# A change to a kernel

A Trainium2 kernel in raw Bass. Each change is traced through the code before it is run; then its result is given, and at the end why.

## The inputs

The reference program's inputs, by name, type and shape:

~~~text
L0_attn_x: float32 [2, 2048, 256]
L0_attn_Wq: float32 [256, 256]
L0_attn_bq: float32 [256]
L0_attn_Wk: float32 [256, 256]
L0_attn_bk: float32 [256]
L0_attn_Wv: float32 [256, 256]
L0_attn_bv: float32 [256]
L0_attn_Wo: float32 [256, 256]
L0_attn_bo: float32 [256]
L0_ffn_w1: float32 [8, 256, 128]
L0_ffn_b1: float32 [8, 128]
L0_ffn_w2: float32 [8, 128, 256]
L0_ffn_b2: float32 [8, 256]
L0_ffn_centroids: float32 [8, 256]
L0_ffn_w_route: float32 [8, 256]
L0_c: float32 [2, 256]
L0_wmod: float32 [256, 1536]
~~~

## The kernel

This version passes the check below. Parts that the changes do not touch are left out, as marked.

~~~python
import math
import concourse.bass as bass
from concourse import mybir
from contextlib import ExitStack
F32 = mybir.dt.float32
F32R = mybir.dt.float32r
ALU = mybir.AluOpType
ACT = mybir.ActivationFunctionType
AXX = mybir.AxisListType.X
P = 128
LN_EPS = 1e-5
DEN_EPS = 1e-6
NORM_EPS2 = 1e-24
GATE_MIN = 0.25
class Unit:
    def __init__(self, it, h, n_units, per_batch):
        self.it, self.h, self.n_units, self.per_batch = it, h, n_units, per_batch
    def plus(self, d):
        k = self.h + d
        return Unit(self.it + k // 2 if k // 2 else self.it, k % 2, self.n_units, self.per_batch)
    def __bool__(self):
        return not isinstance(self.it, int) or 0 <= 2 * self.it + self.h < self.n_units
    def nth(self, i):
        return isinstance(self.it, int) and 2 * self.it + self.h == i
    def count(self, n=1, c=0):
        return self.it * (2 * n) + (self.h * n + c)
    def tile(self, t):
        return self.it * 4 + (2 * self.h + t)
    def batch(self):
        return self.it // (self.per_batch // 2)
def wait(eng, sem, value):
    if isinstance(value, int) and value <= 0:
# ... lines 33 to 39 stand in the diff
    NE, _, HID = w1.shape
    NC = E // P
    NT = S // P
    NU = NT // 2
    UPB = NU // B
    D = 16
    NH = E // D
    assert NC == 2 and HID == P and NE == 8 and B == 2 and UPB % 2 == 0 and NU >= 8
    NP = NE // 2
    ctx = ExitStack()
    with ctx:
        def sb(name, shape, dt=F32):
            return ctx.enter_context(nc.sbuf_tensor(name, shape, dt))
        def sem(name):
            return ctx.enter_context(nc.semaphore(name))
        def unit(u):
            return Unit(u // 2, u % 2, NU, UPB)
        def pipeline(eng, step, start, loop_from, loop_to, stop=NU):
            for u in range(start, loop_from):
                step(unit(u))
            with eng.Fori(loop_from // 2, loop_to // 2) as it:
                for h in range(2):
                    step(Unit(it, h, NU, UPB))
            for u in range(loop_to, stop):
                step(unit(u))
# ... lines 65 to 67 left out
        ones_r = sb("ones_r", [P, P], F32R)
        ones_f = ones_r[:, :].bitcast(F32)
# ... lines 70 to 72 left out
        c_sb = sb("c_sb", [P, NC, B])
        c_exp = sb("c_exp", [P, NC, B])
        c_den = sb("c_den", [P, NC, B])
        c_rec = sb("c_rec", [P, NC, B])
        c_silu = sb("c_silu", [P, NC, B])
        early = sb("early", [P, NC * 6 * E])
        wmod_sb = early[:, :].rearrange("p (c n) -> p c n", c=NC)
# ... lines 80 to 83 left out
        mod_col = sb("mod_col", [P, 4, B])
        mod_row = sb("mod_row", [P, B, 5, E])
# ... lines 86 to 89 left out
        wqkv_hi, wqkv_lo = (setup_r[:, i * n_qkv:(i + 1) * n_qkv].rearrange("p (c n) -> p c n", c=NC) for i in range(2))
        wqkv_raw = q_sb[:, 0:NC * 3, :].rearrange("p (c k) e -> p c (k e)", c=NC)
        m_hi = sb("m_hi", [P, B, NC, E], F32R)
        m_lo = sb("m_lo", [P, B, NC, E], F32R)
# ... lines 94 to 98 left out
        bqk_raw, bo_raw = setup_f[0:33, 0:2 * E], setup_f[0:B, 2 * E:3 * E]
        b2_raw = setup_f[0:NE, 3 * E:4 * E]
        mod_of = setup_f[0:B, 4 * E:8 * E].rearrange("b (k e) -> b k e", k=4)
        ga_bo = hid_g[0:B, 0, 0, :]
        bqk_t = setup_r[0:33, 2 * n_qkv:2 * n_qkv + 2 * E]
        b2_t = setup_r[0:NE, 2 * n_qkv + 2 * E:2 * n_qkv + 3 * E]
        gate_sign, gate_abs, gate_size = (q_sb[0:B, 8 + 2 * k:10 + 2 * k, :] for k in range(3))
        bqk_r = sb("bqk_r", [P, 2 * E], F32R)
        cols_sb = sb("cols_sb", [P, NC * 2 * NE + NC + NE])
        route_raw = cols_sb[:, 0:NC * 2 * NE].rearrange("p (c n) -> p c n", c=NC)
        bv_sb = cols_sb[:, NC * 2 * NE:NC * 2 * NE + NC]
        b1_sb = cols_sb[:, NC * 2 * NE + NC:]
# ... lines 111 to 119 left out
        b2_r = sb("b2_r", [P, E], F32R)
        route_r = sb("route_r", [P, NC, 4 * NE], F32R)
        cent_sq = sb("cent_sq", [P, NC, NE])
# ... lines 123 to 132 left out
        tr_hi = sb("tr_hi", [P, 2, NC, 2 * P], F32R)
        tr_lo = sb("tr_lo", [P, 2, NC, 2 * P], F32R)
# ... lines 135 to 139 left out
        k_sum = sb("k_sum", [P, B, E])
        kv_acc = sb("kv_acc", [P, B, NC, 64])
        ksum_row = sb("ksum_row", [P, B, E])
# ... lines 143 to 155 left out
        bank = [ctx.enter_context(nc.psum_tensor(f"bank{i}", [P, 512], F32)) for i in range(8)]
        chunks = "p (c n) -> p c n"
        mod_dram = nc.dram_tensor("mod_dram", (B, 5, E), F32, kind="Internal").ap()
        g_dram = nc.dram_tensor("g_dram", (2, NE, 2 * P), F32, kind="Internal").ap()
        xn = bank[7][:, :].rearrange("p (t e) -> p t e", t=2)
        lgT = bank[1][0:4 * NE, 0:2 * P]
        lg = bank[1][:, 2 * P:2 * P + 8 * NE].rearrange("p (t k) -> p t k", t=2)
# ... lines 163 to 176 stand in the diff
        cent_done = sem("cent_done"); cent_n2_ready = sem("cent_n2_ready"); cent_ready = sem("cent_ready")
        cent_sq_ready = sem("cent_sq_ready"); route_step = sem("route_step"); route_ready = sem("route_ready")
        b2_split = sem("b2_split"); b2_ready = sem("b2_ready")
        w_hi_done = sem("w_hi_done"); w_ready = sem("w_ready")
        a_bo = sem("a_bo")
        bqk_step = sem("bqk_step"); bqk_ready = sem("bqk_ready")
        a_st = sem("a_st"); a_eps = sem("a_eps"); a_stats = sem("a_stats"); a_pow = sem("a_pow"); a_rstd = sem("a_rstd")
        a_xn = sem("a_xn"); a_tp = sem("a_tp"); a_hf = sem("a_hf"); a_hi = sem("a_hi"); a_lo = sem("a_lo")
        a_qk = sem("a_qk"); a_v = sem("a_v"); a_exp = sem("a_exp"); a_vs = sem("a_vs"); a_neg = sem("a_neg")
        a_fm = sem("a_fm"); a_kst = sem("a_kst"); a_kv = sem("a_kv"); a_acc = sem("a_acc")
        f_ksum = sem("f_ksum"); f_ksrow = sem("f_ksrow"); f_step = sem("f_step"); f_kvm = sem("f_kvm")
        f_m = sem("f_m"); f_m_read = sem("f_m_read"); f_ready = sem("f_ready")
        o_prod = sem("o_prod"); o_den = sem("o_den"); o_z = sem("o_z"); o_qz = sem("o_qz"); o_tp = sem("o_tp")
        o_hi = sem("o_hi"); o_lo = sem("o_lo"); o_y = sem("o_y"); o_x1 = sem("o_x1")
        e_st = sem("e_st"); e_stats = sem("e_stats"); e_eps = sem("e_eps"); e_pow = sem("e_pow")
        e_rstd = sem("e_rstd"); e_xn = sem("e_xn"); e_xc = sem("e_xc")
        e_h = sem("e_h"); e_sq = sem("e_sq"); e_n2 = sem("e_n2"); e_rn = sem("e_rn")
        e_tp = sem("e_tp"); e_hi = sem("e_hi"); e_lo = sem("e_lo")
        e_route = sem("e_route"); e_lgn = sem("e_lgn"); e_gstep = sem("e_gstep"); e_cos = sem("e_cos"); e_logit = sem("e_logit"); e_gnat = sem("e_gnat")
        e_top = sem("e_top"); e_shift = sem("e_shift"); e_gexp = sem("e_gexp"); e_gT = sem("e_gT"); e_gThi = sem("e_gThi"); e_gThi2 = sem("e_gThi2"); e_gTr = sem("e_gTr")
        g_put = sem("g_put"); g_got = [sem(f"g_got{p}") for p in range(NP)]
        e_f1 = sem("e_f1"); e_gelu = sem("e_gelu"); e_mul = sem("e_mul")
        e_hhi = sem("e_hhi"); e_hlo = sem("e_hlo"); e_hlo_v = sem("e_hlo_v")
        e_f2 = sem("e_f2"); e_yg = sem("e_yg"); e_y = sem("e_y")
        last_f2 = sem("last_f2"); last_scaled = sem("last_scaled"); last_y = sem("last_y")
        met_v = sem("met_v"); met_g = sem("met_g"); met_s = sem("met_s")
# ... lines 203 to 206 left out
        def lo_made(u, p):
            if p < 0:
                u, p = u.plus(-1), p + NP
            if u.nth(NU - 1) or u.nth(NU - 2):
                return e_hlo_v, u.count(NP, p + 1) - NP * (NU - 2)
            return e_hlo, u.count(NP, p + 1)
        def sums(u, t):
            return bank[7 * t][:, 0:E] if u.nth(NU - 1) else bank[6][:, t * E:(t + 1) * E]
        def kv_bank(u):
            return bank[2] if u.nth(NU - 1) else bank[6 + u.h]
# ... lines 217 to 221 left out
        def _(sp):
            def load_x(it, h):
                t = it * 4 + 2 * h
                wait(sp, x_in[h], it * 16)
                sp.dma_start(x_sb[:, bass.ds(t, 2), :], x_tiles[:, bass.ds(t, 2), :]).then_inc(x_in[h], 16)
            x_tiles = x.rearrange("(t p) e -> p t e", p=P)
            out_tiles = out.rearrange("(t p) e -> p t e", p=P)
            def load_wmod(k):
                cols_k = slice(k * 2 * E, (k + 1) * 2 * E)
# ... lines 231 to 237 stand in the diff
            load_x(1, 0)
            load_x(1, 1)
            sp.dma_start(w1_raw[:, 0, :, :], w1[:, 0:P, :].rearrange("e p j -> p e j")).then_inc(d_w, 16)
# ... lines 241 to 252 stand in the diff
                wait(sp, e_y, u.count(1, 1))
                sp.dma_start(out_tiles[:, bass.ds(u.tile(0), 2), :],
                             x_sb[:, bass.ds(u.tile(0), 2), :]).then_inc(y_out[u.h], 16)
            def put_gates(u):
                wait(sp, e_gT, u.count(1, 1))
                sp.dma_start(g_dram[u.h, :, :], gT_f[0:NE, u.h, :]).then_inc(g_put, 16)
            def spread_gates(u, p):
                if p == 0:
                    wait(sp, g_put, u.count(16, 16))
                wait(sp, e_mul, u.count(NP, p + 1 - NP))
                sp.dma_start(g_bc[:, p, :, :], g_dram[u.h, 2 * p:2 * p + 2, :].partition_broadcast(P))\
# ... lines 264 to 274 left out
            pipeline(sp, step_e, -1, 2, NU - 2)
            for t in range(2):
                sp.wait_ge(last_y, t + 1)
                sp.dma_start(out_tiles[:, NT - 2 + t, :], x_sb[:, NT - 2 + t, :]).then_inc(y_out[1], 16)
            sp.wait_ge(y_out[0], 16 * (NU // 2))
            sp.wait_ge(y_out[1], 16 * (NU // 2 + 1))
        @block.gpsimd
        def _(pool):
            gp = nc.gpsimd
            gp.memset(ident[:, :], 0.0).then_inc(const_step, 1)
            gp.memset(head_mask[:, :], 1.0).then_inc(const_step, 1)
            gp.memset(minus_half[:, :], -0.5)
            gp.memset(euler[:, :], math.e)
            pool.wait_ge(const_step, 2)
            gp.affine_select(out=ident[:, :], in_=ident[:, :], compare_op=ALU.not_equal, fill=1.0,
                             base=0, pattern=[[-1, P]], channel_multiplier=1).then_inc(const_step, 1)
            heads = head_mask[:, :].rearrange("p (h d) -> p h d", d=D)
            gp.affine_select(out=heads, in_=heads, compare_op=ALU.is_ge, fill=0.0,
                             base=0, pattern=[[-D, P // D], [0, D]], channel_multiplier=1).then_inc(const_step, 1)
            pool.wait_ge(const_step, 4)
            gp.affine_select(out=heads, in_=heads, compare_op=ALU.is_ge, fill=0.0,
                             base=D - 1, pattern=[[D, P // D], [0, D]], channel_multiplier=-1)\
              .then_inc(const_ready, 1)
            gp.memset(k_sum[:, :, :], 0.0).then_inc(a_kst, 1)
            def make_rstd(u, eps, power, done):
                h = u.h
                gp.tensor_scalar(neg_mean[:, h, :], mv[:, h, :, 0], -1.0, None, ALU.mult)
                gp.tensor_scalar(var_eps[:, h, :], mv[:, h, :, 1], LN_EPS, None, ALU.add).then_inc(eps, 1)
                wait(pool, eps, u.count(1, 1))
                gp.tensor_tensor(rstd[:, h, :], var_eps[:, h, :], minus_half[:, 0:2], ALU.pow).then_inc(power, 1)
                wait(pool, power, u.count(1, 1))
                gp.tensor_tensor(neg_mr[:, h, :], neg_mean[:, h, :], rstd[:, h, :], ALU.mult).then_inc(done, 1)
# ... lines 307 to 310 left out
            def split_lo(u):
# ... lines 312 to 314 left out
                gp.tensor_tensor(tr_lo[:, h, :, :], tr_f[:, h, :, :], tr_hi[:, h, :, :].bitcast(F32), ALU.subtract)\
                  .then_inc(a_lo, 1)
            def add_ksum(u):
                b = u.batch()
                for t in range(2):
                    wait(pool, a_fm, u.count(2, t + 1))
                    wait_alone(pool, met_g, a_kst, u.count(2, t + 1))
                    add = gp.tensor_tensor(k_sum[:, b, :], k_sum[:, b, :], k_sb[:, u.h, t, :], ALU.add)
                    add.then_inc(a_kst, 1)
            def add_bo(u):
                wait_alone(pool, met_g, a_xn, u.count(1, 1))
                xt = x_sb[:, bass.ds(u.tile(0), 2), :]
                gp.tensor_tensor(xt, xt, of_batch(mod_row[:, :, 4, :], u.batch()).to_broadcast([P, 2, E]), ALU.add)\
                  .then_inc(a_bo, 1)
            def step_a(u):
                if u.plus(2):
                    rstd_a(u.plus(2))
                if u.plus(1):
                    split_lo(u.plus(1))
                if u.plus(-1):
                    add_ksum(u.plus(-1))
                if u.nth(2):
# ... lines 337 to 356 stand in the diff
                    pool.wait_ge(f_ksrow, 1)
                if u.nth(5):
                    pool.wait_ge(f_ksrow, B)
                wait_alone(pool, met_g, o_z, u.count(1, 0))
                q4 = q_sb[:, bass.ds(u.tile(0), 2), :].rearrange("p t (h d) -> p t h d", d=D)
                ks = of_batch(ksum_row, u.batch()).rearrange("p o (h d) -> p o h d", d=D).to_broadcast([P, 2, NH, D])
                gp.tensor_tensor(prod[:, :, 0:D].rearrange("p (t h) d -> p t h d", t=2), q4, ks, ALU.mult)\
                  .then_inc(o_prod, 1)
            def make_qz(u):
# ... lines 366 to 370 left out
                gp.tensor_tensor(n4, q4, z4, ALU.mult).then_inc(o_qz, 1)
            def rstd_e(u):
                wait(pool, e_stats, u.count(1, 1))
                if u.nth(0):
# ... lines 375 to 377 left out
            def norm_e(u):
                wait(pool, e_lgn, u.count(1, -1))
                wait_alone(pool, met_g, e_sq, u.count(2, 2))
                gp.tensor_scalar(h_n2[:, u.h, :], h_n2[:, u.h, :], NORM_EPS2, None, ALU.max).then_inc(e_n2, 1)
                wait(pool, e_n2, u.count(1, 1))
                gp.tensor_tensor(h_rn[:, u.h, :], h_n2[:, u.h, :], minus_half[:, 0:2], ALU.pow)\
                  .then_inc(e_rn, 1)
            def lo_e(u, p):
                if u.nth(NU - 1) or u.nth(NU - 2):
# ... lines 387 to 389 left out
                gp.tensor_tensor(hid_lo[:, p, :, :], hid_g[:, p % 2, :, :], hid_hi[:, p, :, :].bitcast(F32),
                                 ALU.subtract).then_inc(e_hlo, 1)
            def exp_gates(u):
                wait(pool, e_top, u.count(1, 1))
                gp.tensor_tensor(second_by[:, :], top[:, :, 1], top[:, :, 0], ALU.subtract).then_inc(e_shift, 1)
                wait(pool, e_shift, u.count(1, 1))
                gp.tensor_tensor(g_second[:, :], euler[:, :], second_by[:, :], ALU.pow).then_inc(e_gexp, 1)
            def add_experts(u):
                wait_alone(pool, met_g, e_yg, u.count(1, 1))
                xt = x_sb[:, bass.ds(u.tile(0), 2), :]
                gp.tensor_tensor(xt, xt, y_g[:, :, :], ALU.add).then_inc(e_y, 1)
            def lo_gates(u):
                if not u.plus(-1) or u.nth(NU - 1):
# ... lines 403 to 408 left out
                gp.tensor_tensor(gT_r[32:32 + NE, u.h, :], gT_f[0:NE, u.h, :], gT_r[0:NE, u.h, :].bitcast(F32),
                                 ALU.subtract).then_inc(e_gTr, 1)
            def step_e(u):
# ... lines 412 to 434 left out
                if u.nth(-1):
                    for j in (3, 2, 1):
                        add_bo(unit(NU - j))
            def normalise_centroids():
                pool.wait_ge(cent_n2_ready, 1)
                gp.tensor_tensor(cent_rn[:, :], cent_n2[:, :], minus_half[:, :], ALU.pow).then_inc(cent_ready, 1)
            step_a(u0)
            step_a(unit(1))
            step_a(unit(2))
            normalise_centroids()
            pipeline(gp, step_a, 3, 4, NU - 4, NU - 2)
            pool.wait_ge(f_ksrow, 1)
            gp.memset(prod[:, :, D:D + 1], DEN_EPS)
            make_prod(u0)
            step_a(unit(NU - 2))
            make_qz(u0)
            make_prod(unit(1))
            make_qz(unit(1))
            step_a(unit(NU - 1))
            rstd_e(u0)
# ... lines 455 to 457 left out
            make_prod(unit(3))
            add_bo(unit(NU - 4))
            norm_e(u0)
            rstd_e(unit(1))
            pipeline(gp, step_e, -1, 2, NU - 6)
        @block.scalar
# ... lines 464 to 473 stand in the diff
            def normalise(u):
                wait(act, a_rstd, u.count(1, 1))
                wait(act, a_tp, u.count(1, -1))
                for t in range(2):
                    last = ac.activation(nat[:, u.h, t, :], x_sb[:, u.tile(t), :], ACT.Identity,
                                         bias=neg_mr[:, u.h, t:t + 1], scale=rstd[:, u.h, t:t + 1])
                last.then_inc(a_xn, 1)
            def modulate(u, b):
# ... lines 482 to 484 left out
                for c in range(NC):
                    last = ac.activation(tr_f[:, u.h, c, :], tp[:, c, :], ACT.Identity,
                                         bias=of_batch(mod_col[:, c, :], b), scale=of_batch(mod_col[:, 2 + c, :], b))
                last.then_inc(a_hf, 1)
            def negative_part(u, t):
                wait(act, a_qk, u.count(2, t + 1))
                ac.activation(e_sb[:, t, :], bank[2 + t][:, :], ACT.Relu, scale=-1.0).then_inc(a_neg, 1)
            def exp_qk(u, t):
                wait(act, a_neg, u.count(2, t + 1))
                ac.activation(e_sb[:, t, :], e_sb[:, t, :], ACT.Exp, scale=-1.0).then_inc(a_exp, 1)
            def keep_v(u):
                wait(act, a_v, u.count(1, 1))
                wait(act, a_kv, u.count(1, -1))
                ac.activation(v_sb[:, u.h, :, :].rearrange("p t e -> p (t e)"), bank[4 + u.h][:, :], ACT.Copy)\
                  .then_inc(a_vs, 1)
            def step_a(u):
                negative_part(u, 0)
                if u.plus(1):
                    modulate(u.plus(1), u.plus(1).batch())
                exp_qk(u, 0)
                negative_part(u, 1)
                exp_qk(u, 1)
                if u.plus(2):
                    normalise(u.plus(2))
                if not u.nth(NU - 1):
# ... lines 510 to 518 stand in the diff
            def hi_o(u):
                wait(act, o_tp, u.count(1, 1))
                wait(act, o_y, u.count(1, 0))
                ac.activation(qz_hi[:, :, :].rearrange("p c n -> p (c n)"), bank[0][:, :], ACT.Copy).then_inc(o_hi, 1)
            def normalise_e(u):
                wait(act, e_rstd, u.count(1, 1))
                if u.nth(0):
                    act.wait_ge(a_acc, NU - 1)
                wait(act, e_h, u.count(1, 0))
                for t in range(2):
                    last = ac.activation(xn[:, t, :], x_sb[:, u.tile(t), :], ACT.Identity,
                                         bias=neg_mr[:, u.h, t:t + 1], scale=rstd[:, u.h, t:t + 1])
                last.then_inc(e_xn, 1)
            def square(u):
                wait(act, e_h, u.count(1, 1))
                wait(act, e_rn, u.count(1, -1))
                for t in range(2):
                    wait(act, e_sq, u.count(2, t))
                    ac.activation(sq[:, :], nat[:, u.h, t, :], ACT.Square,
                                  accum_out=h_n2[:, u.h, t:t + 1]).then_inc(e_sq, 1)
            def hi_e(u):
                wait(act, e_tp, u.count(1, 1))
                wait(act, e_f1, u.count(NP, -NP))
                ac.activation(tr_hi[:, u.h, :, :].rearrange("p c n -> p (c n)"), bank[0][:, :], ACT.Copy)\
                  .then_inc(e_hi, 1)
            def keep_gates(u):
                wait(act, e_gT, u.count(1, 1))
                wait(act, e_f2, u.count(NP, 1 - 2 * NP))
                ac.activation(gT_r[0:NE, u.h, :], gT_f[0:NE, u.h, :], ACT.Copy).then_inc(e_gThi, 1)
                ac.activation(gT_r[64:64 + NE, u.h, :], gT_f[0:NE, u.h, :], ACT.Copy).then_inc(e_gThi2, 1)
            def gelu(u, p):
                wait(act, e_f1, u.count(NP, p + 1))
                for j in range(2):
                    e = 2 * p + j
                    half = bank[2 + p][:, 2 * P * j:2 * P * (j + 1)]
                    last = ac.activation(half, half, ACT.Gelu, bias=b1_sb[:, e:e + 1])
                last.then_inc(e_gelu, 1)
            def hi_hid(u, p):
                wait(act, e_mul, u.count(NP, p + 1))
                wait(act, e_f2, u.count(NP, p + 1 - NP))
                ac.activation(hid_hi[:, p, :, :].rearrange("p j n -> p (j n)"),
                              hid_g[:, p % 2, :, :].rearrange("p j n -> p (j n)"), ACT.Copy).then_inc(e_hhi, 1)
# ... lines 561 to 584 left out
            pipeline(ac, step_a, 0, 2, NU - 4, NU - 1)
            hi_o(u0)
            step_a(unit(NU - 1))
            hi_o(unit(1))
            keep_v(unit(NU - 1))
            normalise_e(u0)
            square(u0)
            hi_e(u0)
            pipeline(ac, step_e, -1, 2, NU - 4)
        @block.tensor
        def _(pe):
            te = nc.tensor
            def mm3(out_ap, l_hi, l_lo, r_hi, r_lo, start, stop, shared=False):
                te.matmul(out_ap, l_hi, r_hi, start=start, stop=False, skip_group_check=shared)
                te.matmul(out_ap, l_hi, r_lo, start=False, stop=False, skip_group_check=shared)
                return te.matmul(out_ap, l_lo, r_hi, start=False, stop=stop, skip_group_check=shared)
            def transposes(of, to):
                dst = to[:, :].rearrange(chunks, c=NC)
                for c in range(NC):
                    for t in range(2):
                        last = te.transpose(dst[:, c, t * P:(t + 1) * P], of[:, t, c * P:(c + 1) * P],
                                            ident[:, :])
                return last
            def tp_a(u):
                wait(pe, a_xn, u.count(1, 1))
                wait(pe, a_hf, u.count(1, -1))
                if u.nth(NU - 2):
                    pe.wait_ge(f_ksrow, 1)
                if u.nth(NU - 1):
                    pe.wait_ge(f_m_read, 1)
                transposes(nat[:, u.h, :, :], bank[u.h]).then_inc(a_tp, 1)
            def qk(u, t):
                h = u.h
                if t == 0:
# ... lines 619 to 629 stand in the diff
                if u.nth(1):
                    pe.wait_ge(cent_n2_ready, 1)
                for t in range(2):
                    tok = slice(t * P, (t + 1) * P)
                    for c in range(NC):
                        last = mm3(bank[4 + h][:, t * E:(t + 1) * E], tr_hi[:, h, c, tok], tr_lo[:, h, c, tok],
                                   wqkv_hi[:, c, 2 * E:3 * E], wqkv_lo[:, c, 2 * E:3 * E], c == 0, c == NC - 1)
                last.then_inc(a_v, 1)
            def kv(u):
                h = u.h
# ... lines 640 to 647 stand in the diff
                            f = slice(c * P + half, c * P + half + 64)
                            last = te.matmul(kv_bank(u)[half:half + 64, c * 64:(c + 1) * 64], v_sb[:, h, t, f],
                                             k_sb[:, h, t, f], start=(t == 0), stop=(t == 1))
# ... lines 651 to 663 stand in the diff
                for c in range(NC):
                    last = te.matmul(bank[5][:, k * B:(k + 1) * B], wmod_sb[:, c, k * P:(k + 1) * P],
                                     c_silu[:, c, :], start=(c == 0), stop=(c == NC - 1))
# ... lines 667 to 689 stand in the diff
            def make_m(b, to):
                pe.wait_ge(f_kvm, b + 1)
                for c in range(NC):
                    last = te.matmul(to[:, c * E:(c + 1) * E], kv_m[:, c, :], wo_sb[:, c, :], start=True, stop=True)
                last.then_inc(f_m, 1)
            pe.wait_ge(a_hf, NU - 3)
            sum_k(0, bank[0][:, 0:E])
            step_a(unit(NU - 3))
            pe.wait_ge(d_wo, 16)
# ... lines 699 to 705 left out
            def attend(u):
                b = u.batch()
                wait(pe, o_lo, u.count(1, 1))
                for t in range(2):
                    tok = slice(t * P, (t + 1) * P)
                    to = bank[0][:, t * E:(t + 1) * E]
                    for c in range(NC):
                        last = mm3(to, qz_hi[:, c, tok], qz_lo[:, c, tok], m_hi[:, b, c, :], m_lo[:, b, c, :],
# ... lines 714 to 720 left out
            def route(u):
# ... lines 722 to 724 left out
                for c in range(NC):
                    for k, part in enumerate((tr_hi, tr_lo)):
                        last = te.matmul(lgT, route_r[:, c, :], part[:, h, c, :],
                                         start=(c == 0 and k == 0), stop=(c == NC - 1 and k == 1))
                last.then_inc(e_route, 1)
            def first(u, p):
                h = u.h
                wait(pe, e_mul, u.count(NP, p + 1 - NP))
                if u.nth(0) and p == 0:
                    pe.wait_ge(a_acc, NU + 1)
                if u.nth(0) and p == 2:
                    pe.wait_ge(f_m_read, B)
                for j in range(2):
                    e = 2 * p + j
                    to = bank[2 + p][:, 2 * P * j:2 * P * (j + 1)]
                    for c in range(NC):
                        last = mm3(to, w1_hi[:, c, e, :], w1_lo[:, c, e, :], tr_hi[:, h, c, :], tr_lo[:, h, c, :],
                                   c == 0, c == NC - 1)
                last.then_inc(e_f1, 1)
            def second(u, p):
                wait(pe, *lo_made(u, p))
                if u.nth(0) and p == 0:
                    pe.wait_ge(f_ready, B)
                    pe.wait_ge(b2_ready, 1)
                if p == 0:
                    wait(pe, e_gTr, u.count(1, 1))
                    wait(pe, e_gThi2, u.count(1, 1))
                    if not u.nth(NU - 1):
                        wait(pe, e_yg, u.count(1, 0))
                for t in range(2):
                    tok = slice(t * P, (t + 1) * P)
                    to = sums(u, t)
                    if p == 0:
                        te.matmul(to, gT_r[:, u.h, tok], b2_r[:, :], start=(t == 0 or u.nth(NU - 1)), stop=False, skip_group_check=True)
                    for j in range(2):
                        e = 2 * p + j
                        last = mm3(to, hid_hi[:, p, j, tok], hid_lo[:, p, j, tok], w2_hi[:, e, :],
                                   w2_lo[:, e, :], False, p == NP - 1 and j == 1, True)
                last.then_inc(e_f2, 1)
            def second_at_end():
                p = NP - 1
                pe.wait_ge(e_hhi, NU * NP)
                for t in range(2):
                    for j in range(2):
                        for w2_part in (w2_hi, w2_lo):
                            te.matmul(sums(unit(NU - 1), t), hid_hi[:, p, j, t * P:(t + 1) * P],
                                      w2_part[:, 2 * p + j, :], start=False, stop=False, skip_group_check=True)
                wait(pe, *lo_made(unit(NU - 1), p))
                for t in range(2):
                    for j in range(2):
                        last = te.matmul(sums(unit(NU - 1), t), hid_lo[:, p, j, t * P:(t + 1) * P],
                                         w2_hi[:, 2 * p + j, :], start=False, stop=(j == 1), skip_group_check=True)
                    last.then_inc(last_f2, 1)
            def step_e(u):
                if u and not u.nth(0):
# ... lines 780 to 782 left out
                if u and not u.nth(0):
                    first(u, 1)
                if u.nth(-1):
# ... lines 786 to 790 left out
                if u.nth(-1):
# ... lines 792 to 806 left out
            step_a(unit(NU - 2))
            qk(unit(NU - 1), 0)
            tp_o(u0)
            qk(unit(NU - 1), 1)
            pe.wait_ge(f_ready, 1)
            attend(u0)
# ... lines 813 to 818 left out
            tp_e(u0)
            pe.wait_ge(w_ready, NU)
            pe.wait_ge(route_ready, 1)
            route(u0)
            pipeline(te, step_e, -1, 2, NU - 4)
# ... lines 824 to 826 left out
        def _(dve):
            ve = nc.vector
            TT = ve.tensor_tensor
            for rows in (bqk_r[:, :], b2_r[:, :], gT_r[:, :, :], g_nat[:, :, :]):
                last = ve.memset(rows.bitcast(F32), 0.0)
            last.then_inc(zero_rows, 1)
            ve.memset(ones_r[:, :].bitcast(F32), 1.0).then_inc(ones_ready, 1)
# ... lines 834 to 845 left out
            def stats_a(u):
                stats_of(u, lambda: dve.wait_ge(x_in[u.h], (u.it + 1) * 16), a_st, a_stats, a_rstd)
            u0 = unit(0)
            stats_a(u0)
            dve.wait_ge(c_exp_ready, 1)
            ve.tensor_scalar(c_den[:, :, :], c_exp[:, :, :], 1.0, None, ALU.add).then_inc(silu_step, 1)
            dve.wait_ge(silu_step, 1)
# ... lines 853 to 859 stand in the diff
            ve.tensor_scalar(mod_col[:, 2:4, :], mc[:, 2:4, :], 1.0, None, ALU.add).then_inc(modcol_ready, 1)
            def split_a(u):
                h = u.h
# ... lines 863 to 868 stand in the diff
            last.then_inc(qkv_ready, 1)
# ... lines 870 to 875 stand in the diff
                ve.tensor_copy(b2_r[0:NE, :], b2_raw)
                ve.tensor_copy(b2_r[32:32 + NE, :], b2_raw)
                ve.tensor_copy(b2_t, b2_raw).then_inc(b2_split, 1)
                dve.wait_ge(b2_split, 1)
                TT(b2_r[64:64 + NE, :], b2_raw, b2_t.bitcast(F32), ALU.subtract).then_inc(b2_ready, 1)
            def clip_centroids():
                dve.wait_ge(cent_done, 1)
                ve.tensor_scalar(cent_n2[:, :], bank[5][:, 0:NE], NORM_EPS2, None, ALU.max).then_inc(cent_n2_ready, 1)
            def split_route():
                n = 2 * NE
                dve.wait_ge(cent_ready, 1)
                TT(route_raw[:, :, 0:NE], route_raw[:, :, 0:NE],
                   cent_rn[:, :].rearrange("p (o e) -> p o e", o=1).to_broadcast([P, NC, NE]), ALU.mult)\
                    .then_inc(route_step, 1)
                dve.wait_ge(route_step, 1)
                ve.tensor_copy(route_r[:, :, 0:n], route_raw).then_inc(route_step, 1)
# ... lines 892 to 917 stand in the diff
                wait(dve, a_exp, u.count(2, t + 1))
                if t == 0:
                    wait(dve, a_kv, u.count(1, -1))
                    wait(dve, a_kst, u.count(2, -1))
                ve.scalar_tensor_tensor(q_sb[:, u.tile(t), :], bank[2 + t][:, 0:E], 1.0, e_sb[:, t, 0:E],
                                        ALU.add, ALU.max)
                ve.scalar_tensor_tensor(k_sb[:, h, t, :], bank[2 + t][:, E:2 * E], 1.0, e_sb[:, t, E:2 * E],
                                        ALU.add, ALU.max).then_inc(a_fm, 1)
            def add_kv(u):
# ... lines 927 to 930 left out
                TT(acc, acc, kv_bank(u)[:, 0:P], ALU.add).then_inc(a_acc, 1)
            def split_weights(u):
                i = u.count(1, 0)
                if isinstance(i, int):
                    dve.wait_ge(d_w, 48)
                src = w_raw[:, bass.ds(i, 1), :]
                hi = w_hi[:, bass.ds(i, 1), :]
                ve.tensor_copy(hi, src).then_inc(w_hi_done, 1)
                wait(dve, w_hi_done, u.count(1, 1))
                TT(w_lo[:, bass.ds(i, 1), :], src, hi.bitcast(F32), ALU.subtract).then_inc(w_ready, 1)
            def step_a(u):
                if u.plus(-2):
                    add_kv(u.plus(-2))
                if not u.nth(0) and not u.nth(1):
                    split_weights(u)
                if u.plus(1):
                    split_a(u.plus(1))
                feature_map(u, 0)
                feature_map(u, 1)
                if u.nth(0) or u.nth(1):
                    split_weights(u)
                if u.nth(3):
                    split_b2()
                    split_route()
                if u.plus(3):
# ... lines 956 to 964 stand in the diff
                dve.wait_ge(f_ksrow, b + 1)
                dve.wait_ge(a_acc, UPB * (b + 1) + 1)
                wait(dve, f_m, b)
                for c in range(NC):
                    for half in HALVES:
                        rows = slice(half, half + 64)
                        last = ve.scalar_tensor_tensor(kv_b[rows, c, :],
                                                       ksum_row[rows, b, c * P + half:c * P + half + 64],
                                                       bv_sb[rows, c:c + 1], kv_acc[rows, b, c, :], ALU.mult, ALU.add)
                last.then_inc(f_step, 1)
                dve.wait_ge(f_step, 2 * b + 1)
                for half in HALVES:
                    rows = slice(half, half + 64)
                    mask = head_mask[rows, half:half + 64].rearrange("p (o n) -> p o n", o=1).to_broadcast([64, NC, 64])
                    last = TT(kv_m[rows, :, half:half + 64], kv_b[rows, :, :], mask, ALU.mult)
                last.then_inc(f_kvm, 1)
            def split_m(b, product):
                dve.wait_ge(f_m, b + 1)
                for c in range(NC):
                    last = TT(m_f[:, c, :], product[:, c * E:(c + 1) * E], mod_row[:, b, 0, :], ALU.mult)
# ... lines 985 to 990 left out
            def denominators(u):
                wait(dve, o_prod, u.count(1, 1))
                wait(dve, o_qz, u.count(1, 0))
                ve.tensor_reduce(den[:, :, :].rearrange("p t h -> p (t h)"), prod, axis=AXX, op=ALU.add).then_inc(o_den, 1)
# ... lines 995 to 1000 left out
            def add_attention(u):
                wait(dve, o_y, u.count(1, 1))
                if u.nth(0):
                    dve.wait_ge(a_bo, NU - 4)
                if u.nth(NU - 4):
                    dve.wait_ge(a_bo, NU)
                xt = x_sb[:, bass.ds(u.tile(0), 2), :]
                TT(xt, xt, bank[0][:, :].rearrange("p (t e) -> p t e", t=2), ALU.add).then_inc(o_x1, 1)
            def stats_e(u):
                def x_ready():
                    if u.nth(0):
# ... lines 1012 to 1014 left out
            def modulate_e(u):
                h, b = u.h, u.batch()
                if u.nth(0):
# ... lines 1018 to 1020 left out
                shift_b, cb = (of_batch(mod_row[:, :, k, :], b).to_broadcast([P, 2, E]) for k in (1, 2))
                TT(xn, xn, cb, ALU.mult).then_inc(e_xc, 1)
# ... lines 1023 to 1025 left out
                TT(nat[:, h, :, :], xn, shift_b, ALU.add).then_inc(e_h, 1)
            def lo_e(u):
                h = u.h
                wait(dve, e_hi, u.count(1, 1))
                TT(tr_lo[:, h, :, :].rearrange("p c n -> p (c n)"), bank[0][:, :],
                   tr_hi[:, h, :, :].rearrange("p c n -> p (c n)").bitcast(F32), ALU.subtract).then_inc(e_lo, 1)
            def gate(u, p):
# ... lines 1033 to 1036 left out
                TT(hid_g[:, s, :, :].rearrange("p j n -> p (j n)"), bank[2 + p][:, :],
                   g_bc[:, p, :, :].rearrange("p j n -> p (j n)"), ALU.mult).then_inc(e_mul, 1)
# ... lines 1039 to 1044 left out
            def gates_a(u):
# ... lines 1046 to 1053 left out
                TT(cos, cos, h_rn[:, u.h, :].rearrange("p (t k e) -> p t k e", k=1, e=1).to_broadcast([P, 2, 2, NE]),
                   ALU.mult).then_inc(e_cos, 1)
                wait(dve, e_cos, u.count(1, 1))
                ve.tensor_reduce(logit, lg.rearrange("p t (k e) -> p t e k", e=NE), axis=AXX, op=ALU.add)\
# ... lines 1058 to 1063 left out
                TT(first_of[:, :, :], logit, top[:, :, 0:1].to_broadcast([P, 2, NE]), ALU.is_ge)
                TT(second_of, logit, top[:, :, 1:2].to_broadcast([P, 2, NE]), ALU.is_ge).then_inc(e_gstep, 1)
            def gates_b(u):
                wait(dve, e_gstep, u.count(G, 1))
                wait(dve, e_gexp, u.count(1, 1))
                for t in range(2):
                    last = ve.scalar_tensor_tensor(g_sel[:, t, :], second_of[:, t, :], g_second[:, t:t + 1],
                                                   first_of[:, t, :], ALU.mult, ALU.max)
                last.then_inc(e_gstep, 1)
                wait(dve, e_gstep, u.count(G, 2))
                ve.tensor_reduce(g_sum[:, :], g_sel, axis=AXX, op=ALU.add).then_inc(e_gstep, 1)
# ... lines 1075 to 1078 left out
                TT(g_nat[:, :, 0:NE], g_sel, rec, ALU.mult).then_inc(e_gnat, 1)
# ... lines 1080 to 1087 left out
            def scale_experts(u):
# ... lines 1089 to 1091 left out
                TT(y_g, bank[6][:, :].rearrange("p (t e) -> p t e", t=2),
                   of_batch(mod_row[:, :, 3, :], b).to_broadcast([P, 2, E]), ALU.mult).then_inc(e_yg, 1)
# ... lines 1094 to 1162 left out
            for t in range(2):
                dve.wait_ge(last_f2, t + 1)
                TT(y_g[:, t, :], sums(unit(NU - 1), t), mod_row[:, B - 1, 3, :], ALU.mult).then_inc(last_scaled, 1)
                dve.wait_ge(last_scaled, t + 1)
                xt = x_sb[:, NT - 2 + t, :]
                TT(xt, xt, y_g[:, t, :], ALU.add).then_inc(last_y, 1)
def kernel(**inputs):
# ... lines 1170 to 1173 left out
    B, S, E = a["attn_x"].shape
# ... lines 1175 to 1197 left out
~~~

## The check

Each version is built for the chip and then run in the instruction-level simulator with its race detector on. The run must end, and the outputs must be finite and agree with the reference within bounds. A version can fail by a data race, a semaphore race, a deadlock, NaN or inf, wrong values, a read of memory that it has not written, or a refusal by the build. The simulator fills memory that was never written with NaN and refuses most reads of bytes that still belong to an earlier tile. The race detector takes semaphore waits and drains, with what follows from them, as order. Queue order serves between TensorE's matmuls and transposes, except in the row-tile case below; on another engine it does not order a compute instruction's write after an earlier compute instruction's read, whatever the distance. It also counts as data races, when nothing orders them, two engines on one PSUM bank and 32-partition quadrant, reads included; two matmuls from different row tiles of one tiling mode into one bank and quadrant; and two Pool instructions in which different Q7 cores both read or both write the same 16 partitions, the cores being counted from each operand's start partition. A wait on an engine's compute instruction covers its earlier compute instructions. Most reads of SBUF or PSUM bytes last written under another tensor's name are refused, padding included.

## Change 1, to the kernel above

~~~diff
--- before.py
+++ after.py
@@ -33,7 +33,8 @@
         return
     eng.wait_ge(sem, value)
 HALVES = (0, 64)
-N_SMALL = 5
+WARM = 14
+N_SMALL = 3
 def adaln_block(nc, x, wqkvT, rows, cols, woT, w1, w2, b2, cT, wmod, out):
     S, E = x.shape
     B = cT.shape[1]
@@ -163,14 +164,14 @@
         scratch = bank[1][:, 2 * P + 8 * NE:]
         logit, second_of, g_sel = (
             scratch[:, 2 * i * NE:2 * (i + 1) * NE].rearrange("p (t e) -> p t e", t=2) for i in range(3))
-        d_c = sem("d_c"); d_wmod = [sem(f"d_wmod{k}") for k in range(3)]; d_qkv = sem("d_qkv")
-        d_wo = sem("d_wo"); d_w = sem("d_w"); d_small = sem("d_small")
+        d_c = sem("d_c"); d_wmod = [sem(f"d_wmod{k}") for k in range(3)]; d_qkv = [sem(f"d_qkv{c}") for c in range(NC)]
+        d_wo = sem("d_wo"); d_w = sem("d_w"); d_small = sem("d_small"); d_bias = sem("d_bias")
         x_in = [sem(f"x_in{h}") for h in range(2)]
         y_out = [sem(f"y_out{h}") for h in range(2)]
         const_step = sem("const_step"); const_ready = sem("const_ready")
         c_exp_ready = sem("c_exp_ready"); silu_step = sem("silu_step"); silu_ready = sem("silu_ready")
         modcol_done = sem("modcol_done"); modcol_ready = sem("modcol_ready")
-        modrow_done = sem("modrow_done"); modrow_step = sem("modrow_step"); modrow_ready = sem("modrow_ready")
+        modrow_done = sem("modrow_done"); modrow_step = sem("modrow_step"); modrow_read = sem("modrow_read"); modrow_ready = sem("modrow_ready")
         mod_put = sem("mod_put"); mod_got = sem("mod_got")
         qkv_step = sem("qkv_step"); qkv_ready = sem("qkv_ready")
         zero_rows = sem("zero_rows"); ones_ready = sem("ones_ready")
@@ -231,7 +232,8 @@
                 sp.dma_start(wmod_sb[:, :, cols_k], wmod_chunks[:, :, cols_k]).then_inc(d_wmod[k], 16)
             load_x(0, 0)
             load_wmod(0)
-            sp.dma_start(wqkv_raw[:, :, :], wqkvT.rearrange("(c p) n -> p c n", p=P)).then_inc(d_qkv, 16)
+            for c in range(NC):
+                sp.dma_start(wqkv_raw[:, c, :], wqkvT[c * P:(c + 1) * P, :]).then_inc(d_qkv[c], 16)
             load_x(0, 1)
             load_wmod(1)
             load_wmod(2)
@@ -241,12 +243,15 @@
             sp.dma_start(w1_raw[:, 1, :, :], w1[:, P:2 * P, :].rearrange("e p j -> p e j")).then_inc(d_w, 16)
             sp.dma_start(w2_raw, w2.rearrange("e p d -> p e d")).then_inc(d_w, 16)
             sp.dma_start(wo_sb[:, :, :], woT.rearrange("(c p) n -> p c n", p=P)).then_inc(d_wo, 16)
+            for it in range(2, 4):
+                load_x(it, 0)
+                load_x(it, 1)
             sp.wait_ge(modrow_ready, 1)
             sp.dma_start(mod_dram[:, 0:4, :], mod_of).then_inc(mod_put, 16)
             sp.dma_start(mod_dram[:, 4, :], ga_bo).then_inc(mod_put, 16)
             sp.wait_ge(mod_put, 32)
             sp.dma_start(mod_row[:, :, :, :], mod_dram.partition_broadcast(P)).then_inc(mod_got, 16)
-            with sp.Fori(2, NU // 2) as it:
+            with sp.Fori(4, NU // 2) as it:
                 for h in range(2):
                     load_x(it, h)
             def store(u):
@@ -337,20 +342,15 @@
                     pool.wait_ge(mod_got, 16)
                 if u.plus(-2) and not u.plus(-2).nth(NU - 4) and not u.plus(-2).nth(NU - 3):
                     add_bo(u.plus(-2))
-            def split_bqk():
-                pool.wait_ge(d_small, 16 * N_SMALL)
-                pool.wait_ge(zero_rows, 1)
+            def low_bqk():
                 pool.wait_ge(a_rstd, 1)
-                gp.tensor_copy(bqk_t[32:33, :], bqk_raw[32:33, :]).then_inc(bqk_step, 1)
-                pool.wait_ge(bqk_step, 1)
-                gp.tensor_copy(bqk_r[0:1, :], bqk_raw[0:1, :]).then_inc(bqk_step, 1)
                 pool.wait_ge(bqk_step, 2)
                 gp.tensor_tensor(bqk_r[32:33, :], bqk_raw[32:33, :], bqk_t[32:33, :].bitcast(F32), ALU.subtract)\
                   .then_inc(bqk_ready, 1)
                 pool.wait_ge(bqk_ready, 1)
             u0 = unit(0)
             rstd_a(u0)
-            split_bqk()
+            low_bqk()
             rstd_a(u0.plus(1))
             def make_prod(u):
                 if u.nth(0):
@@ -464,10 +464,11 @@
         def _(act):
             ac = nc.scalar
             act.dma_start(c_sb[:, :, :], cT.rearrange("(c p) b -> p c b", p=P)).then_inc(d_c, 16)
+            act.dma_start(bqk_raw[0:1, :], rows[:, 0:2 * E]).then_inc(d_bias, 16)
+            act.dma_start(bqk_raw[32:33, :], rows[:, 0:2 * E]).then_inc(d_bias, 16)
             act.wait_ge(d_c, 16)
             ac.activation(c_exp[:, :, :], c_sb[:, :, :], ACT.Exp, scale=-1.0).then_inc(c_exp_ready, 1)
-            small = [(bqk_raw[0:1, :], rows[:, 0:2 * E]), (bqk_raw[32:33, :], rows[:, 0:2 * E]),
-                     (bo_raw, rows[0, 2 * E:3 * E].partition_broadcast(B)), (cols_sb[:, :], cols), (b2_raw, b2[0:NE, :])]
+            small = [(bo_raw, rows[0, 2 * E:3 * E].partition_broadcast(B)), (cols_sb[:, :], cols), (b2_raw, b2[0:NE, :])]
             assert len(small) == N_SMALL
             for to, of in small:
                 act.dma_start(to, of).then_inc(d_small, 16)
@@ -510,9 +511,10 @@
                     keep_v(u)
             u0 = unit(0)
             normalise(u0)
-            act.wait_ge(d_qkv, 16)
-            for c in range(NC):
-                ac.activation(wqkv_hi[:, c, :], wqkv_raw[:, c, :], ACT.Copy).then_inc(qkv_step, 1)
+            act.wait_ge(zero_rows, 1)
+            act.wait_ge(d_bias, 32)
+            ac.activation(bqk_t[32:33, :], bqk_raw[32:33, :], ACT.Copy).then_inc(bqk_step, 1)
+            ac.activation(bqk_r[0:1, :], bqk_raw[0:1, :], ACT.Copy).then_inc(bqk_step, 1)
             act.wait_ge(modcol_ready, 1)
             modulate(u0, 0)
             normalise(u0.plus(1))
@@ -619,11 +621,13 @@
                     wait(pe, a_lo, u.count(1, 1))
                 tok = slice(t * P, (t + 1) * P)
                 wait(pe, a_fm, u.count(2, t - 1))
-                te.matmul(bank[2 + t][:, :], ones_r[:, :], bqk_r[:, :], start=True, stop=False)
                 for c in range(NC):
-                    last = mm3(bank[2 + t][:, :], tr_hi[:, h, c, tok], tr_lo[:, h, c, tok],
-                               wqkv_hi[:, c, 0:2 * E], wqkv_lo[:, c, 0:2 * E], False, c == NC - 1)
-                last.then_inc(a_qk, 1)
+                    mm3(bank[2 + t][:, :], tr_hi[:, h, c, tok], tr_lo[:, h, c, tok],
+                        wqkv_hi[:, c, 0:2 * E], wqkv_lo[:, c, 0:2 * E], c == 0, False)
+                if u.nth(0) and t == 0:
+                    pe.wait_ge(ones_ready, 1)
+                    pe.wait_ge(bqk_ready, 1)
+                te.matmul(bank[2 + t][:, :], ones_r[:, :], bqk_r[:, :], start=False, stop=True).then_inc(a_qk, 1)
             def v(u):
                 h = u.h
                 wait(pe, a_vs, u.count(1, -1))
@@ -640,8 +644,8 @@
                 wait(pe, a_fm, u.count(2, 2))
                 wait(pe, a_vs, u.count(1, 1))
                 wait(pe, a_acc, u.count(1, 0))
-                if u.nth(0):
-                    pe.wait_ge(modrow_ready, 1)
+                if u.nth(1):
+                    pe.wait_ge(modrow_read, 2)
                 for c in range(NC):
                     for t in range(2):
                         for half in HALVES:
@@ -651,13 +655,18 @@
                 last.then_inc(a_kv, 1)
             def step_a(u):
                 qk(u, 0)
-                if u.plus(1):
+                if u.plus(1) and not u.nth(0):
                     tp_a(u.plus(1))
                 qk(u, 1)
+                if u.nth(0):
+                    tp_a(u.plus(1))
                 v(u)
                 if u.plus(-1):
                     kv(u.plus(-1))
             u0 = unit(0)
+            pe.wait_ge(zero_rows, 1)
+            for _ in range(WARM):
+                te.matmul(bank[3][:, 0:E], b2_r[:, 0:P], b2_r[:, :], start=True, stop=True)
             pe.wait_ge(d_wmod[0], 16)
             pe.wait_ge(silu_ready, 1)
             for k in range(4):
@@ -667,23 +676,25 @@
             last.then_inc(modcol_done, 1)
             pe.wait_ge(const_ready, 1)
             tp_a(u0)
+            def square_centroids():
+                pe.wait_ge(cent_sq_ready, 1)
+                for c in range(NC):
+                    last = te.matmul(bank[5][:, 0:NE], ones_f, cent_sq[:, c, :], start=(c == 0), stop=(c == NC - 1))
+                last.then_inc(cent_done, 1)
             def mod_rows(k):
                 pe.wait_ge(d_wmod[1 + k], 16)
+                wait(pe, modrow_read, k)
                 for c in range(NC):
-                    last = te.matmul(bank[6 + k][0:B, :], c_silu[:, c, :], wmod_sb[:, c, 2 * E * (k + 1):2 * E * (k + 2)],
+                    last = te.matmul(bank[7][0:B, :], c_silu[:, c, :], wmod_sb[:, c, 2 * E * (k + 1):2 * E * (k + 2)],
                                      start=(c == 0), stop=(c == NC - 1))
                 last.then_inc(modrow_done, 1)
+            pe.wait_ge(qkv_ready, 1)
+            step_a(u0)
             mod_rows(0)
-            pe.wait_ge(ones_ready, 1)
-            pe.wait_ge(qkv_ready, 1)
-            pe.wait_ge(bqk_ready, 1)
-            step_a(u0)
+            square_centroids()
+            step_a(unit(1))
             mod_rows(1)
-            pe.wait_ge(cent_sq_ready, 1)
-            for c in range(NC):
-                last = te.matmul(bank[5][:, 0:NE], ones_f, cent_sq[:, c, :], start=(c == 0), stop=(c == NC - 1))
-            last.then_inc(cent_done, 1)
-            pipeline(te, step_a, 1, 2, NU - 4, NU - 3)
+            pipeline(te, step_a, 2, 2, NU - 4, NU - 3)
             def sum_k(b, to):
                 pe.wait_ge(a_kst, 2 * UPB * (b + 1) + 1)
                 te.matmul(to, ones_f, k_sum[:, b, :], start=True, stop=True).then_inc(f_ksum, 1)
@@ -853,7 +864,8 @@
             ve.reciprocal(c_rec[:, :, :], c_den[:, :, :]).then_inc(silu_step, 1)
             dve.wait_ge(silu_step, 2)
             TT(c_silu[:, :, :], c_sb[:, :, :], c_rec[:, :, :], ALU.mult).then_inc(silu_ready, 1)
-            stats_a(u0.plus(1))
+            dve.wait_ge(d_qkv[0], 16)
+            ve.tensor_copy(wqkv_hi[:, 0, :], wqkv_raw[:, 0, :]).then_inc(qkv_step, 1)
             dve.wait_ge(modcol_done, 1)
             mc = bank[5][:, 0:4 * B].rearrange("p (k b) -> p k b", b=B)
             ve.tensor_copy(mod_col[:, 0:2, :], mc[:, 0:2, :])
@@ -863,6 +875,8 @@
                 wait(dve, a_hf, u.count(1, 1))
                 wait(dve, a_v, u.count(1, -1))
                 ve.tensor_copy(tr_hi[:, h, :, :], tr_f[:, h, :, :]).then_inc(a_hi, 1)
+            dve.wait_ge(d_qkv[1], 16)
+            ve.tensor_copy(wqkv_hi[:, 1, :], wqkv_raw[:, 1, :]).then_inc(qkv_step, 1)
             for c in range(NC):
                 dve.wait_ge(qkv_step, c + 1)
                 last = TT(wqkv_lo[:, c, :], wqkv_raw[:, c, :], wqkv_hi[:, c, :].bitcast(F32), ALU.subtract)
@@ -870,6 +884,7 @@
             split_a(u0)
             dve.wait_ge(a_hi, 1)
             TT(tr_lo[:, 0, :, :], tr_f[:, 0, :, :], tr_hi[:, 0, :, :].bitcast(F32), ALU.subtract).then_inc(a_lo, 1)
+            stats_a(u0.plus(1))
             dve.wait_ge(d_small, 16 * N_SMALL)
             TT(cent_sq[:, :, :], route_raw[:, :, 0:NE], route_raw[:, :, 0:NE], ALU.mult).then_inc(cent_sq_ready, 1)
             def split_b2():
@@ -892,26 +907,22 @@
                 dve.wait_ge(route_step, 2)
                 TT(route_r[:, :, n:2 * n], route_raw, route_r[:, :, 0:n].bitcast(F32), ALU.subtract)\
                     .then_inc(route_ready, 1)
-            def mod_rows():
-                dve.wait_ge(modrow_done, 2)
-                ga, shift_b = (bank[6][0:B, k * E:(k + 1) * E] for k in range(2))
-                cb, gb = (bank[7][0:B, k * E:(k + 1) * E] for k in range(2))
-                ve.tensor_copy(mod_of[:, 1, :], shift_b)
-                ve.tensor_scalar(mod_of[:, 2, :], cb, 1.0, None, ALU.add)
-                both = ((0, ga), (1, gb))
-                for i, src in both:
-                    last = ve.tensor_scalar(gate_sign[:, i, :], src, 0.0, 2.0, ALU.is_ge, ALU.mult)
-                last.then_inc(modrow_step, 1)
-                dve.wait_ge(modrow_step, 1)
-                for i, src in both:
-                    last = ve.scalar_tensor_tensor(gate_abs[:, i, :], gate_sign[:, i, :], -1.0, src, ALU.add, ALU.mult)
-                last.then_inc(modrow_step, 1)
-                dve.wait_ge(modrow_step, 2)
-                ve.tensor_scalar(gate_size, gate_abs, GATE_MIN, None, ALU.max).then_inc(modrow_step, 1)
-                dve.wait_ge(modrow_step, 3)
-                ve.scalar_tensor_tensor(mod_of[:, 0:4:3, :], gate_sign, -1.0, gate_size, ALU.add, ALU.mult)\
-                  .then_inc(modrow_step, 1)
-                dve.wait_ge(modrow_step, 4)
+            def mod_rows(k):
+                dve.wait_ge(modrow_done, k + 1)
+                sources = [bank[7][0:B, i * E:(i + 1) * E] for i in range(2)]
+                gate, other = sources[k], sources[1 - k]
+                ve.tensor_scalar(mod_of[:, 1 + k, :], other, float(k), None, ALU.add)
+                ve.tensor_scalar(gate_sign[:, k, :], gate, 0.0, 2.0, ALU.is_ge, ALU.mult).then_inc(modrow_step, 1)
+                dve.wait_ge(modrow_step, 3 * k + 1)
+                ve.scalar_tensor_tensor(gate_abs[:, k, :], gate_sign[:, k, :], -1.0, gate, ALU.add, ALU.mult)\
+                  .then_inc(modrow_read, 1)
+                dve.wait_ge(modrow_read, k + 1)
+                ve.tensor_scalar(gate_size[:, k, :], gate_abs[:, k, :], GATE_MIN, None, ALU.max).then_inc(modrow_step, 1)
+                dve.wait_ge(modrow_step, 3 * k + 2)
+                ve.scalar_tensor_tensor(mod_of[:, 3 * k, :], gate_sign[:, k, :], -1.0, gate_size[:, k, :],
+                                        ALU.add, ALU.mult).then_inc(modrow_step, 1)
+            def bias_o():
+                dve.wait_ge(modrow_step, 6)
                 TT(ga_bo, bo_raw, mod_of[:, 0, :], ALU.mult).then_inc(modrow_ready, 1)
             def feature_map(u, t):
                 h = u.h
@@ -956,9 +967,12 @@
                     stats_a(u.plus(3))
             stats_a(unit(2))
             step_a(u0)
-            mod_rows()
+            mod_rows(0)
             clip_centroids()
-            pipeline(ve, step_a, 1, 4, NU - 4, NU - 3)
+            step_a(unit(1))
+            mod_rows(1)
+            bias_o()
+            pipeline(ve, step_a, 2, 4, NU - 4, NU - 3)
             def mask_kv(b, sums):
                 dve.wait_ge(f_ksum, b + 1)
                 ve.tensor_copy(ksum_row[:, b, :], sums).then_inc(f_ksrow, 1)
~~~

### Trace

1. Hunks in order.
 - Constants: `WARM = 14`, `N_SMALL = 3`.
 - Semaphores: `d_qkv` becomes a list; `d_bias` and `modrow_read` are new.
 - SP: the wqkv load is split per chunk; x loads for it = 2, 3 move before the `modrow_ready` wait, and the loop starts at 4.
 - Pool: `split_bqk` becomes `low_bqk` (one subtraction).
 - ACT: two bias DMAs move first; ACT now makes `bqk_t` and `bqk_r[0:1]`, and no longer makes `wqkv_hi`.
 - PE `qk`: the bias matmul moves last.
 - PE `kv`: the `modrow_ready` wait at unit 0 becomes `modrow_read` 2 at unit 1.
 - PE `step_a`: `tp_a` is later in unit 0. Warm matmuls go to bank 3.
 - PE `mod_rows(k)`: both use bank 7. `square_centroids` moves, and the pipeline starts at 2.
 - DVE: `wqkv_hi` copies, later `stats_a(1)`, `mod_rows` per k, `bias_o`, pipeline from 2.

2. wqkv path. SP fills `wqkv_raw[:, c, :]` and increments `d_qkv[c]`; DVE waits 16 for each before its copy. The `qkv_step` values 1 and 2 are awaited before the subtraction, which ends in `qkv_ready`. PE waits `qkv_ready` before `step_a(u0)`. The raw bytes alias `q_sb` tiles 0 to 5. Does `feature_map(0, 0)` overwrite them after an unordered DVE read? It waits `a_exp`, hence `a_qk`, hence PE's wait on `qkv_ready`, which covers those reads. Closed.

3. Bias path. The DVE memset of `bqk_r` precedes `zero_rows`; ACT waits `zero_rows` 1 and `d_bias` 32, then writes `bqk_t[32:33]` and `bqk_r[0:1]`, taking `bqk_step` to 2. Pool waits 2 and writes `bqk_r[32:33]`, then `bqk_ready`. PE waits `bqk_ready` and `ones_ready` before the first bias matmul. With `start` on c == 0 only and the bias matmul last with `stop=True`, the bank 2 or 3 group stays whole; the bias adds onto set bits over all 512 columns. Both partitions are legal starts, 0 and 32. Bias sound.

4. Warm matmuls. PE waits `zero_rows`, reads zeros of `b2_r`, and writes bank 3 columns 0 to 255. The later bank 3 writer is `qk(0, 1)` on the same queue. The rewrite of `b2_r` by DVE at unit 3 follows `a_exp` waits that follow PE matmuls issued later; the Trainium skill's TensorE page says matmuls complete in program order. No reader of bank 3 exists before `a_qk`. Closed.

5. Start-up deadlock? DVE gets past `modcol_done` (PE after warm matmuls), gives `modcol_ready`, and ACT modulates unit 0. DVE splits it, then does `stats_a(1)`. Pool's `low_bqk` needs only `a_rstd` 1 and ACT's two copies, then `rstd_a(1)` gets `a_stats`. ACT's `normalise(1)` needs `a_rstd` 2 and feeds `tp_a(1)`, which PE now reaches after `qk(0, 1)`. ACT `modulate(1)` waits for it; PE's `qk(0, 1)` waits `a_fm` 0, so it does not depend on ACT. No cycle.

6. `square_centroids` writes bank 5 after `step_a(u0)`; `v(unit(1))` also writes bank 5. The line `if u.nth(1): pe.wait_ge(cent_n2_ready, 1)` is reached from `step_a(unit(1))`, which is static, so `nth(1)` is true. DVE gives `cent_n2_ready` after `mod_rows(0)`, whose `modrow_done` 1 comes before it on PE. Ordered.

7. DVE `mod_rows(k)` values. k = 0: gate is `sources[0]`, and `sources[1] + 0` goes to `mod_of[:, 1]`. k = 1: gate is `sources[1]`, and `sources[0] + 1` goes to row 2. The gates go to rows 0 and 3. `modrow_step` passes 1, 2, 3 then 4, 5, 6; the waits are 1, 2, 4, 5, 6. Matches the old arithmetic. `modrow_read` becomes k + 1 on the last read of bank 7.

8. Bank 7 between the two rows matmuls. PE `mod_rows(1)` does `wait(pe, modrow_read, 1)` before rewriting bank 7, so DVE's first reads are over. That side is ordered.

9. Bank 7 between the second rows read and `kv(unit 1)`. `kv_bank(u)` is `bank[6 + u.h]`, so unit 0 uses bank 6 and unit 1 uses bank 7. The guard is `if u.nth(1): pe.wait_ge(modrow_read, 2)`. Where is `kv` of unit 1 called? From `step_a` of unit 2. The call is now `pipeline(te, step_a, 2, 2, NU - 4, NU - 3)`: `range(2, 2)` is empty, so unit 2 is the first half of `Fori(1, ...)`, with `it` a loop value. `u.plus(-1)` on `Unit(it, 0)` has k = -1, k // 2 = -1, giving `Unit(it - 1, 1)`. `nth` returns `isinstance(self.it, int) and ...`, which is False for the loop value. The guard is never emitted. The only static calls of `kv` around it are for unit 0 (from `step_a(unit(1))`) and units near the end.

10. Does another wait order it? On the first loop trip PE waits:
 - `a_lo` 3 for unit 2. Pool's `split_lo(2)` uses DVE's `split_a(2)`, inside DVE `step_a(unit(1))`.
 - `a_fm` 3 and 4 in `qk`, and 4 in `kv`: DVE `feature_map(1, 1)`.
 - `a_xn` 4 and `a_hf` 2 in `tp_a(3)`. The statistics of unit 3 come from DVE `step_a(u0)`.
 - `a_vs` 1 and 2, from ACT `keep_v`.
 - `a_acc` count(1, 0) = 1 for unit 1. The waits elsewhere on `NU + 1` show one increment besides the NU additions. `add_kv(0)` runs in DVE `step_a` of unit 2, after `mod_rows(1)`, but value 1 is already supplied by that initial one, since `kv(0)` with value 0 comes before any addition and `f_` waits use `UPB * (b + 1) + 1`.
 DVE's `mod_rows(1)` comes after `step_a(unit(1))`, so no value in the list depends on its bank 7 reads. Nothing orders those reads before the `kv(1)` matmuls.

11. The overlap: DVE reads `bank[7][0:B]`, quadrant 0, for the add, the sign and the abs. `kv(1)` writes `bank[7][0:64, ...]`, including quadrant 0 and columns 0 to 127, which also hold gate or scale data. The Trainium skill's PSUM page says TensorE and VectorE on one bank and quadrant at once is a collision. The detector needs no timing overlap, only missing order.

12. Remaining places. SP's early loads for it = 2, 3 wait `x_in[h]` at it * 16, and the loop then goes on from 4; NU = 16 here allows both. `bo_raw`, `cols_sb` and `b2_raw` give `d_small` 48, as awaited. `gate_*` tiles 8 to 13 of `q_sb` are first rewritten at unit 4, past `modrow_ready` or later waits in program flow. Nothing earlier fails.

13. Ranking: the unguarded `kv(1)` write against DVE's `mod_rows(1)` reads of bank 7 is present on every schedule; no deadlock or build refusal comes before it. The forecast is a data race on PSUM bank 7.

Verdict before the run: it fails with a data race (chance of passing: 4 in 100).

### Result

The version failed with a data race.

~~~text
PsumBankConflict: PSUM bank conflict (core 0): PE WRITE(bank7) and the earlier DVE READ(bank7) both use PSUM bank 7, partitions 0-31, and nothing orders them: the earlier instruction is DVE instruction #61 and engine PE is only synchronized with DVE instructions through #52.
Prior Instruction I-3584 : DVE TensorScalarPtr wait:S[modrow_step]>=4 out=[dt.float32@q_sb_set+2816:[[8192, 2], [1, 256]]] in=[dt.float32@q_sb_set+2304:[[8192, 2], [1, 256]], -1, dt.float32@bank7_set+256:[[512, 2], [1, 256]]] op0=AluOpType.add reverse0=False op1=AluOpType.mult reverse1=False apply_transpose=False is_tensor_scalar_addr=False is_scalar_tensor_tensor=True is_tensor_tensor_scan=False negate_second_output=False  update:S[modrow_read]++1
Current Instruction I-1982 :  PE Matmult wait:S[a_acc]>=R[PE_tmp_1979] out=[dt.float32@bank7_set:[[512, 64], [1, 64]]] in=[dt.float32@k_sb_set+512:[[1024, 128], [1, 64]], dt.float32@v_sb_set+512:[[1024, 128], [1, 64]]] start_tensor_calc=True stop_tensor_calc=False tile_size=(128, 64) tile_position=(0, 0) 
~~~

## Trying a fix

Steps 9 and 10 found it: the PE matmul into bank7 is the `kv` of unit 1, and DVE #61 is the last bank 7 read of `mod_rows(1)`, while PE's waits reach only DVE #52. Unit 2 must be traced statically, so that the existing `modrow_read` guard is emitted.

~~~diff
--- before.py
+++ after.py
@@ -695,5 +695,5 @@
             step_a(unit(1))
             mod_rows(1)
-            pipeline(te, step_a, 2, 2, NU - 4, NU - 3)
+            pipeline(te, step_a, 2, 4, NU - 4, NU - 3)
             def sum_k(b, to):
                 pe.wait_ge(a_kst, 2 * UPB * (b + 1) + 1)
~~~

With units 2 and 3 traced outside the loop, `u.plus(-1)` of unit 2 is static, `nth(1)` holds, and PE waits for `modrow_read` 2 before the first bank 7 write of `kv`. That increment needs only `modrow_done` 2 and DVE's unit 1 work, both fed by earlier PE instructions, so no cycle appears. The loop still starts on an even unit and ends at NU - 4. The remaining risk is a fault in left-out lines, such as later reuse of `early`. Chance of passing: 88 in 100.

The patched version passed the check.

The run confirms that the guard is now emitted and that no deadlock or second fault follows; the patched version was not run on a chip. The patch cures the fault, adding only the order the change intended. The price is two units traced outside the loop. "Unit 2 must be traced statically" is too strong: an unconditional `pe.wait_ge(modrow_read, 2)` after PE's `mod_rows(1)` would also supply the order.

## Why change 1 failed

The rule that decides the case is that two engines may not use one PSUM bank and 32-partition quadrant with nothing ordering them. It is in the check and on the Trainium skill's PSUM page, which gives error 1004 and wrong reads on a chip when the accesses meet. `kv(1)` could also overwrite scale values in columns 0 to 127 before they are read. Before the change, `modrow_ready` was awaited at `kv(0)`, called from the static `step_a(unit(1))`, after all row reads.

The trace in hindsight. The forecast before the run was right. Steps 9 and 10 decided it and hold. Step 10 inferred an initial `a_acc` increment from `NU + 1`, its line being left out; the message is consistent with that, since the matmul waits on `a_acc` and DVE's `mod_rows(1)` is still not covered. Step 5 says too broadly that `qk(0, 1)` does not depend on ACT: it follows `qk(0, 0)`, which needs ACT's bias copies through `bqk_ready`. It does not need ACT's `modulate(1)`, so the step's conclusion stands. The patched version passed, so no other fault stood behind this one in the check.

To carry over. When a one-time wait is guarded by `nth(i)` and moved to another unit, check that the call reaching that unit, `plus` offsets included, is unrolled and not inside the `Fori`, where `nth` is False; if it is inside, another wait has to give the order.
